# A change to a kernel

A Trainium2 kernel in raw Bass. Each change is traced through the code before it is run; then its result is given, and at the end why.

## The inputs

From the reference program:

~~~python
kernel_name = 'mk_macaron_d1_jaxref_r8_c8e35f'
_drawn_inputs = setup_inputs
def setup_inputs(seed: int=0):
    np.random.seed(seed)
    _w = jnp.asarray
    def _L0_attn_setup():
        import jax, jax.numpy as jnp
        import numpy as np
        DIM = 128
        def _circ_conv(x, key):
            D = x.shape[-1]
            return jnp.fft.irfft(jnp.fft.rfft(x, axis=-1) * jnp.fft.rfft(key), n=D, axis=-1)
        def _circ_corr(x, key):
            D = x.shape[-1]
            return jnp.fft.irfft(jnp.fft.rfft(x, axis=-1) * jnp.conj(jnp.fft.rfft(key)), n=D, axis=-1)
        key = jax.random.key(seed)
        k0, k1, k2 = jax.random.split(key, 3)
        B, T, D = (4, 256, DIM)
        x = jax.random.normal(k0, (B, T, D), dtype=jnp.float32)
        bind_key = jax.random.normal(k1, (D,), dtype=jnp.float32) * 0.02
        unbind_key = jax.random.normal(k2, (D,), dtype=jnp.float32) * 0.02
        gate = jnp.ones((1,), dtype=jnp.float32)
        decay = jnp.asarray(0.9, dtype=jnp.float32)
        return {'x': x, 'bind_key': bind_key, 'unbind_key': unbind_key, 'gate': gate, 'decay': decay}
    _L0_attn_in = _L0_attn_setup()
    def _L0_ffn_setup():
        import jax, jax.numpy as jnp
        import numpy as np
        B, T, C, H, E = (1, 32, 128, 256, 8)
        STD = 0.02
        key = jax.random.key(seed)
        ks = jax.random.split(key, 8)
        f32 = jnp.float32
        return {'x': jax.random.normal(ks[0], (B, T, C), f32), 'up': jax.random.normal(ks[1], (E, H, C), f32) * STD, 'gate': jax.random.normal(ks[2], (E, H, C), f32) * STD, 'down': jax.random.normal(ks[3], (E, C, H), f32) * STD, 'router': jax.random.normal(ks[4], (E, C), f32) * STD, 'w_up_s': jax.random.normal(ks[5], (H, C), f32) * STD, 'w_gate_s': jax.random.normal(ks[6], (H, C), f32) * STD, 'w_down_s': jax.random.normal(ks[7], (C, H), f32) * STD}
    _L0_ffn_in = _L0_ffn_setup()
    _d = {'L0_attn_x': _L0_attn_in['x'], 'L0_attn_bind_key': _L0_attn_in['bind_key'], 'L0_attn_unbind_key': _L0_attn_in['unbind_key'], 'L0_attn_gate': _L0_attn_in['gate'], 'L0_attn_decay': _L0_attn_in['decay'], 'L0_ffn_up': _L0_ffn_in['up'], 'L0_ffn_gate': _L0_ffn_in['gate'], 'L0_ffn_down': _L0_ffn_in['down'], 'L0_ffn_router': _L0_ffn_in['router'], 'L0_ffn_w_up_s': _L0_ffn_in['w_up_s'], 'L0_ffn_w_gate_s': _L0_ffn_in['w_gate_s'], 'L0_ffn_w_down_s': _L0_ffn_in['w_down_s']}
    _x0 = _d['L0_attn_x']
    _d['L0_attn_x'] = jax.random.normal(jax.random.fold_in(jax.random.key(seed), 1), (16, 256, 128), dtype=_x0.dtype)
    del _x0
    return _d
def setup_inputs(seed=0):
    import zlib
    import numpy as np
    out = dict(_drawn_inputs(seed))
    spreads = {}
    factors = {'L0_ffn_up': 8.0,
     'L0_ffn_gate': 8.0,
     'L0_ffn_down': 8.0,
     'L0_ffn_router': 8.0,
     'L0_ffn_w_up_s': 8.0,
     'L0_ffn_w_gate_s': 8.0,
     'L0_ffn_w_down_s': 8.0}
    for name, (base, spread) in spreads.items():
        noise = np.random.default_rng([zlib.crc32(name.encode()), seed]).standard_normal(out[name].shape)
        drawn = base * np.exp(spread * noise) if base else spread * noise
        out[name] = jnp.asarray(drawn.astype(out[name].dtype))
    for name, factor in factors.items():
        out[name] = (out[name] * factor).astype(out[name].dtype)
    return out
~~~

## The kernel

This version passes the check below. Parts that the changes do not touch are left out, as marked.

~~~python
from contextlib import ExitStack
import concourse.bass as bass
from concourse import mybir
ALU = mybir.AluOpType
ACT = mybir.ActivationFunctionType
AX = mybir.AxisListType
F32 = mybir.dt.float32
BF16 = mybir.dt.bfloat16
I32 = mybir.dt.int32
P = 128
C = 128
E = 8
SHARED = E
H = 256
HH = H // P
B, T = 16, 256
N = B * T
NT = N // P
TPG = 4
G = NT // TPG
GC = TPG * P
ROW = C + 4
CAP = N + P
X_LOADS = ((0, 1), (1, 2), (2, 4), (4, G))
AHEAD = 3
NB = NT + E - 1
NBL = NB + 1
BU = 8
PAIRS = NBL // 2
LOADS = NBL // BU
WR = 4
AHEAD_UP = 3
AHEAD_DOWN = 2
DUMP = N + E * P
PADS_SP = 5
EPS = 1e-05
DOWN = HH
SHARED_PARTS = [(0, 0)] + [part for g in range(G) for part in ((g, 1), (g + 1, 0), (g, DOWN)) if part[0] < G]
PER_STEP = 2
EARLY = PER_STEP * (G - 1)
LATE = EARLY + 5
ROUTE_STEPS = 7
RSTD_STEPS = 2
N_CONST = 9
N_TABLE_CONST = 5 + BU
def build(nc, x_in, gu_in, dn_in, router_in, bind_in, unbind_in, gate_in, decay_in, out):
    x_dram = x_in.rearrange("b t c -> (b t) c").rearrange("(i p) c -> p i c", p=P)
    out_dram = out.rearrange("b t c -> (b t) c").rearrange("(i p) c -> p i c", p=P)
    dispatched = nc.dram_tensor("dispatched", [E * CAP, ROW], F32, kind="Internal")
    returned = nc.dram_tensor("returned", [DUMP * (E + 1), C], F32, kind="Internal")
    returned_tiles = returned[0:N, :].rearrange("(i p) c -> p i c", p=P)
    with ExitStack() as ctx:
        def sb(name, shape, dt=F32):
            return ctx.enter_context(nc.sbuf_tensor(name, shape, dt))
        def sem(name):
            return ctx.enter_context(nc.semaphore(name))
        gu = sb("gu", [P, E + 1, 2 * H])
        dn = sb("dn", [P, E + 1, HH, C])
        routerT = sb("routerT", [P, E])
        ident = sb("ident", [P, P])
        before = sb("before", [P, P], BF16)
# ... lines 62 to 67 left out
        block_dump = sb("block_dump", [P, NBL])
        minus_half = sb("minus_half", [P, TPG])
        minus_one = sb("minus_one", [P, TPG])
        pads = sb("pads", [P, E, ROW])
        hank_b = sb("hank_b", [P, P])
        hank_u = sb("hank_u", [P, P])
        mix = sb("mix", [P, C])
# ... lines 75 to 95 left out
        pad_row = sb("pad_row", [P, E], I32)
        n_up = sb("n_up", [P, E], I32)
        n_blk = sb("n_blk", [P, E], I32)
        blk = sb("blk", [P, E])
# ... lines 100 to 102 left out
        real_blk = sb("real_blk", [P, NBL])
# ... lines 104 to 106 left out
        blk_from = sb("blk_from", [P, NBL])
        unused = sb("unused", [P, E])
        to_replica = sb("to_replica", [P, NBL], I32)
# ... lines 110 to 112 left out
        tab_row = sb("tab_row", [P, NBL], I32)
        sg = sb("sg", [P, HH, GC])
        hs = sb("hs", [P, 2, HH, GC])
        xs = sb("xs", [P, NBL, ROW])
        token = sb("token", [P, NBL], I32)
        xsT = sb("xsT", [P, 2, 2, P])
        eg = sb("eg", [P, WR, H])
        eh = sb("eh", [P, WR, H])
        wgu = sb("wgu", [P, WR, 2 * H])
        wdn = sb("wdn", [P, WR, HH * C])
        ey = sb("ey", [P, NBL, C])
        back = ey
        bank = [ctx.enter_context(nc.psum_tensor(f"bank{i}", [P, GC], F32)) for i in range(8)]
        tp = {"f": bank[0], "a": bank[1]}
# ... lines 127 to 129 left out
        LOG, RANK, TOT = slice(0, TPG * E), slice(TPG * E, 2 * TPG * E), slice(2 * TPG * E, (2 * TPG + 1) * E)
# ... lines 131 to 155 left out
        pad_sent = sem("pad_sent")
        back_in = [sem(f"back_in{k}") for k in range(G)]
        x1_done = sem("x1_done")
        scan_done, mixed = sem("scan_done"), sem("mixed")
        selfed, x2_done = sem("selfed"), sem("x2_done")
        blk_in = [sem(f"blk_in{b}") for b in range(NBL)]
        blk_out = sem("blk_out")
        blk_tok = sem("blk_tok")
        blk_turn, blk_xT = sem("blk_turn"), sem("blk_xT")
        blk_wgu = sem("blk_wgu")
        blk_gu, blk_silu, blk_mul = sem("blk_gu"), sem("blk_silu"), sem("blk_mul")
        blk_dn, blk_y = sem("blk_dn"), sem("blk_y")
        x3_done, stored = sem("x3_done"), sem("stored")
        block = ctx.enter_context(nc.Block())
        def tiles(buf, k):
            return buf[:, k * TPG:(k + 1) * TPG, :]
        def cols(buf, k):
            return buf[:, k * TPG:(k + 1) * TPG]
        def tile(buf, i):
            return buf[:, bass.ds(i, 1), :].rearrange("p a c -> p (a c)")
        def by_tile(ap):
            return ap.rearrange("p (t e) -> p t e", t=TPG)
        def valid(k):
            return 0 <= k < G
        def steps(body, ahead):
            for k in range(-ahead, G):
                body(k)
        def parts_at(k, i):
            return SHARED_PARTS[PER_STEP * (k - 1) + i:][:1] if 1 <= k < G else []
        def parts_done(last, down):
            return sum((part == DOWN) == down for g, part in SHARED_PARTS[:last])
        def expert_of(digits, b):
            return digits >> 3 * (b % BU) & E - 1
        def y_of(b):
            return bank[2 + b % 2][:, 0:C]
        def load_digits(eng, i):
            return eng.value_load(tab_exp[0:1, i:i + 1], min_val=0, max_val=E ** BU - 1)
        def send_pads(eng, experts):
            for e in experts:
                row = eng.value_load(pad_row[0:1, e:e + 1], min_val=0, max_val=E * CAP - P)
                eng.dma_start(dispatched[bass.ds(row, P), :], pads[:, e, :]).then_inc(pad_sent, 16)
        def wait_pos(eng, s, value):
            if value > 0:
                eng.wait_ge(s, value)
        @block.sync
        def _(sp):
            def load_x(i):
                lo, hi = X_LOADS[i]
                sp.dma_start(xres[:, lo * TPG:hi * TPG, :], x_dram[:, lo * TPG:hi * TPG, :]).then_inc(x_in[i], 16)
            load_x(0)
            load_x(1)
            sp.dma_start(routerT[:], router_in).then_inc(router_ready, 16)
            sp.dma_start(gu[:, SHARED, :], gu_in[:, SHARED, :]).then_inc(shared_in, 16)
            sp.dma_start(dn[:, SHARED, :, :], dn_in[:, SHARED, :, :]).then_inc(shared_in, 16)
            load_x(2)
            for key, hank in ((bind_in, hank_b), (unbind_in, hank_u)):
                windows = bass.AP(key.tensor, 0, [[1, P], [1, P]])
                sp.dma_start(hank[:], windows).then_inc(small_in, 16)
            sp.dma_start(gate[:], gate_in.partition_broadcast(P)).then_inc(small_in, 16)
            sp.dma_start(decay[:, 0:1], decay_in.partition_broadcast(P)).then_inc(small_in, 16)
            load_x(3)
            sp.dma_start(gu[:, 0:E, :], gu_in[:, 0:E, :]).then_inc(experts_in, 16)
            sp.dma_start(dn[:, 0:E, :, :], dn_in[:, 0:E, :, :]).then_inc(experts_in, 16)
            def block_row(b):
                return sp.value_load(tab_row[0:1, b:b + 1], min_val=0, max_val=E * CAP - P)
            sp.wait_ge(table_const, N_TABLE_CONST)
            for f in range(2):
                sp.wait_ge(pads_at, f + 1)
                send_pads(sp, range(0, PADS_SP))
                sp.wait_ge(table_ready, f + 1)
                rows = [block_row(b) for b in range(2)]
                sp.wait_ge(pad_sent, 16 * E * (f + 1))
                sp.wait_ge(sent, 16 * NT * (f + 1))
                for b in range(NBL):
                    row = rows[b] if b < 2 else block_row(b)
                    sp.dma_start(xs[:, b, :], dispatched[bass.ds(row, P), :]).then_inc(blk_in[b], 16)
                sp.wait_ge(blk_out, 16 * NB * (f + 1))
                for k in range(G):
                    sp.dma_start(tiles(back, k),
                                 returned_tiles[:, k * TPG:(k + 1) * TPG, :]).then_inc(back_in[k], 16)
            sp.wait_ge(stored, 16 * G)
        @block.gpsimd
        def _(pool):
            chained = [0]
            small = dict(allow_small_or_imprecise_dtypes=True)
            def chain(ins):
                chained[0] += 1
                ins.then_inc(const_chain, 1)
                pool.wait_ge(const_chain, chained[0])
# ... lines 245 to 263 left out
            def scatter(f, k):
                pool.wait_ge(slotted, f * G + k + 1)
                for i in range(k * TPG, (k + 1) * TPG):
                    nc.gpsimd.indirect_dma_start(
                        dispatched[:, :], bass.IndirectOffsetOnAxis(slot[:, i:i + 1], 0),
                        xn[:, i, :], None, bounds_check=last_row).then_inc(sent, 16)
            def first_ffn(k):
                if valid(k + AHEAD):
                    rstd("f", k + AHEAD, k + AHEAD)
                if valid(k):
                    scatter(0, k)
            def middle(k):
                if valid(k + 4):
                    rstd("a", k + 4, k + 4)
                if valid(k + 2):
                    rstd("f", G + k + 2, k + 2)
                if valid(k):
                    scatter(1, k)
            def experts(f):
                def tokens(pair):
                    pool.wait_ge(blk_turn, f * PAIRS + pair + 1)
                    two = slice(2 * pair, 2 * pair + 2)
                    nc.gpsimd.tensor_tensor(token[:, two], xs[:, two, C].bitcast(I32), to_replica[:, two],
                                            ALU.add).then_inc(blk_tok, 1)
                def send(b):
                    pool.wait_ge(blk_tok, f * PAIRS + b // 2 + 1)
                    pool.wait_ge(blk_y, f * NB + b + 1)
                    nc.gpsimd.indirect_dma_start(
                        returned[:, :], bass.IndirectOffsetOnAxis(token[:, b:b + 1], 0),
                        ey[:, b, :], None, bounds_check=last_back).then_inc(blk_out, 16)
                pool.wait_ge(table_ready, f + 1)
                tokens(0)
                for b in range(NB):
                    if b % 2 == 0 and b + 2 < NBL:
                        tokens(b // 2 + 1)
                    send(b)
            pool.wait_ge(const_made, 3)
            first_ffn(-AHEAD)
            nc.gpsimd.memset(xn[:, :, C + 1:ROW], 0.0).then_inc(const_made, 1)
            chain(nc.gpsimd.memset(ones[:], 1.0))
            nc.gpsimd.affine_select(out=before[:], in_=ones[:], compare_op=ALU.is_gt, fill=0.0, base=0,
                                    pattern=[[1, P]], channel_multiplier=-1).then_inc(const_made, 1)
            nc.gpsimd.iota(by_tile(prefer[:]), [[0, TPG], [-1, E]], base=E, channel_multiplier=0,
                           **small).then_inc(const_made, 1)
            nc.gpsimd.iota(region[:], [[CAP // P, E]], base=0, channel_multiplier=0, **small).then_inc(const_made, 1)
            nc.gpsimd.memset(chosen[:, 0, TPG, :], 0.0).then_inc(const_made, 1)
            for k in range(1 - AHEAD, 1):
                first_ffn(k)
            nc.gpsimd.iota(pad_base[:], [[CAP, E]], base=0, channel_multiplier=0, **small).then_inc(table_const, 1)
            nc.gpsimd.iota(block_no[:], [[1, NBL]], base=0, channel_multiplier=0, **small).then_inc(table_const, 1)
            nc.gpsimd.iota(block_dump[:], [[DUMP, NBL]], base=0, channel_multiplier=0,
                           **small).then_inc(table_const, 1)
            for u in range(BU):
                nc.gpsimd.memset(digit[:, u:u + 1], float(E ** u)).then_inc(table_const, 1)
            chain(nc.gpsimd.memset(upto[:], 1.0))
            nc.gpsimd.affine_select(out=upto[:], in_=upto[:], compare_op=ALU.is_ge, fill=0.0, base=0,
                                    pattern=[[1, E], [-1, E]], channel_multiplier=0).then_inc(table_const, 1)
            chain(nc.gpsimd.memset(pads[:], 0.0))
            nc.gpsimd.iota(pads[:, :, C:C + 1].bitcast(I32), [[P, E], [0, 1]], base=N, channel_multiplier=1,
                           **small).then_inc(table_const, 1)
            for k in range(1, G):
                first_ffn(k)
# ... lines 326 to 329 left out
        def _(act):
            def norm(kind, n, k, dst, at):
                act.wait_ge(rstd_done[kind], (n + 1) * RSTD_STEPS)
                for t in range(TPG):
                    i = k * TPG + t
                    nc.scalar.activation(dst[:, at * TPG + t, 0:C], xres[:, i, :], ACT.Identity,
                                         bias=shift[kind][:, i:i + 1],
                                         scale=scale[kind][:, i:i + 1]).then_inc(normed[kind], 1)
            def add_self(k):
                act.wait_ge(normed["a"], (k + 1) * TPG)
                for i in range(k * TPG, (k + 1) * TPG):
                    last = nc.scalar.activation(xres[:, i, :], xres[:, i, :], ACT.Identity,
                                                bias=shift["a"][:, i:i + 1], scale=scale_more[:, i:i + 1])
                last.then_inc(selfed, 1)
            def evac_rows(n):
                act.wait_ge(turned["f"], n + 1)
                wait_pos(act, gu_done, (n - G + 1) * HH)
                nc.scalar.activation(xnT[:, n % G, :], tp["f"][:], ACT.Copy).then_inc(xnT_ready, 1)
            def shared(f, g, part):
                if part < HH:
                    silu_half(f * G + g, part)
            def silu_half(n, h):
                act.wait_ge(gu_done, n * HH + h + 1)
                wait_pos(act, mult_done, (n - 1) * HH + h + 1)
                nc.scalar.activation(sg[:, h, :], g_ps[h][:], ACT.Silu).then_inc(silu_done, 1)
            def front(f, k):
                n = f * G + k
                if valid(k):
                    evac_rows(n)
                if f == 1 and valid(k + 2):
                    add_self(k + 2)
                if valid(k + 1):
                    norm("f", n + 1, k + 1, xn, k + 1)
                for g, part in parts_at(k, 0):
                    shared(f, g, part)
                if f == 1 and valid(k + 3):
                    wait_pos(act, turned["a"], k + 2)
                    norm("a", k + 3, k + 3, xa, (k + 3) % 2)
                for g, part in parts_at(k, 1):
                    shared(f, g, part)
                if k == G - 1:
                    act.wait_ge(pads_at, f + 1)
                    send_pads(act, range(PADS_SP, E))
            digits = [None]
            def copy_up(b):
                if b % BU == 0:
                    digits[0] = load_digits(act, b // BU)
                nc.scalar.activation(wgu[:, b % WR, :], tile(gu, expert_of(digits[0], b)),
                                     ACT.Copy).then_inc(blk_wgu, 1)
            def before_experts(f):
                for g, part in SHARED_PARTS[EARLY:LATE - 1]:
                    shared(f, g, part)
                wait_pos(act, blk_gu, f * NB)
                act.wait_ge(experts_in, 16 * 2)
                act.wait_ge(table_ready, f + 1)
                for b in range(AHEAD_UP):
                    copy_up(b)
                shared(f, *SHARED_PARTS[LATE - 1])
            def experts(f):
                def evac_pair(pair):
                    act.wait_ge(blk_turn, f * PAIRS + pair + 1)
                    nc.scalar.activation(xsT[:, pair % 2, :, :],
                                         bank[pair % 2][:, 0:2 * P].rearrange("p (s c) -> p s c", s=2),
                                         ACT.Copy).then_inc(blk_xT, 1)
                def silu(b):
                    act.wait_ge(blk_gu, f * NB + b + 1)
                    nc.scalar.activation(eg[:, b % WR, :], bank[4 + b % WR][:, 0:H], ACT.Silu).then_inc(blk_silu, 1)
                evac_pair(0)
                silu(0)
                for b in range(NB):
                    if b + 1 < NB:
                        silu(b + 1)
                    if b == 0:
                        evac_pair(1)
                    if b + AHEAD_UP < NB:
                        copy_up(b + AHEAD_UP)
                    if b % 2 and b + 3 < NBL:
                        evac_pair((b + 3) // 2)
            def first_ffn(k):
                front(0, k)
                if k == 0:
                    act.wait_ge(small_in, 16 * 4)
                    nc.scalar.activation(decay[:, 1:2], decay[:, 0:1], ACT.Tanh, scale=0.5).then_inc(tanh_done, 1)
            nc.scalar.preload_act_table(ACT.Silu)
# ... lines 414 to 427 left out
        def _(dve):
            def stats_of(kind, n, k):
                wait_pos(dve, stats[kind], n)
                for t in range(TPG):
                    moments(kind, k, t)
                aggregate(kind, n, k)
            def moments(kind, k, t):
                nc.vector.bn_stats(st[kind][:, t, :], xres[:, k * TPG + t, :]).then_inc(bn_done[kind], 1)
# ... lines 436 to 445 left out
            def add_half(k, what, done):
                nc.vector.scalar_tensor_tensor(out=tiles(xres, k), in0=what, scalar=0.5, in1=tiles(xres, k),
                                               op0=ALU.mult, op1=ALU.add).then_inc(done, 1)
            def add_back(f, k, done):
                dve.wait_ge(back_in[k], 16 * (f + 1))
                dve.wait_ge(half_done, f * G + k + 1)
                add_half(k, tiles(back, k), done)
            def scan(k):
                dve.wait_ge(turned["a"], k + 1)
                wait_pos(dve, mixed, k - 1)
                nc.vector.tensor_tensor_scan(scanned[:, k % 2, :], keep[:], tp["a"][:], 0.0, ALU.mult,
                                             ALU.add).then_inc(scan_done, 1)
            def add_retrieved(k):
                dve.wait_ge(mixed, k + 1)
                dve.wait_ge(selfed, k + 1)
                nc.vector.tensor_tensor(tiles(xres, k), by_tile(tp["a"][:]), tiles(xres, k),
                                        ALU.add).then_inc(x2_done, 1)
                dve.wait_ge(x2_done, k + 1)
            def shared(f, g, part):
                if part < HH:
                    mult(f * G + g, part)
                else:
                    add_shared(f * G + g, g)
            def mult(n, h):
                dve.wait_ge(silu_done, n * HH + h + 1)
                wait_pos(dve, down_done, n - 1)
                nc.vector.tensor_tensor(hs[:, n % 2, h, :], sg[:, h, :], u_ps[h][:], ALU.mult).then_inc(mult_done, 1)
            def add_shared(n, k):
                dve.wait_ge(down_done, n + 1)
                add_half(k, by_tile(o_ps[:]), half_done)
            def choose(n, q, kind, m, k):
                step = [0]
                def link(ins):
                    step[0] += 1
                    ins.then_inc(route, 1)
                    if valid(k) and step[0] <= TPG:
                        moments(kind, k, step[0] - 1)
                    dve.wait_ge(route, n * ROUTE_STEPS + step[0])
# ... lines 484 to 498 left out
            def place_rows(n, k, q):
                dve.wait_ge(ranked, n + 1)
                wait_pos(dve, slotted, n)
                nc.vector.tensor_tensor(place[:], by_tile(rt[:, RANK]), chosen[:, q, 0:TPG, :],
                                        ALU.mult).then_inc(route, 1)
                dve.wait_ge(route, (n + 1) * ROUTE_STEPS)
                with nc.allow_low_precision("whole numbers"):
                    nc.vector.tensor_reduce(cols(slot, k), place[:], AX.X, ALU.add).then_inc(slotted, 1)
            def front(f, k):
                n, q = f * G + k, k % 2
                kind, later = ("f", k + AHEAD) if f == 0 else ("a", k + 4)
                if f == 0 and valid(later):
                    load = [i for i, (lo, hi) in enumerate(X_LOADS) if lo <= later < hi][0]
                    dve.wait_ge(x_in[load], 16)
                if valid(k):
                    choose(n, q, kind, later, later)
                elif f == 0 and valid(later):
                    stats_of(kind, later, later)
                for g, part in parts_at(k, 0):
                    shared(f, g, part)
                if f == 1 and valid(k + 2):
                    add_retrieved(k + 2)
                    stats_of("f", n + 2, k + 2)
                if valid(k):
                    place_rows(n, k, q)
                if k == G - 1:
                    pads_behind(f)
                for g, part in parts_at(k, 1):
                    shared(f, g, part)
            def before_experts(f):
                block_experts()
                tables()
                for g, part in SHARED_PARTS[EARLY:LATE - 1]:
                    shared(f, g, part)
                first_weights(f)
                shared(f, *SHARED_PARTS[LATE - 1])
            def add_first(k):
                if valid(k + 4):
                    add_back(0, k + 4, x1_done)
                    dve.wait_ge(x1_done, k + 5)
                    if k < 0:
                        stats_of("a", k + 4, k + 4)
            def middle(k):
                if valid(k + 2):
                    scan(k + 2)
                add_first(k)
                front(1, k)
                if k < -2:
                    shared(0, *SHARED_PARTS[k + 2])
            def pads_behind(f):
                dve.wait_ge(totals, f + 1)
                if f == 0:
                    dve.wait_ge(table_const, N_TABLE_CONST)
                wait_pos(dve, table_ready, f)
                nc.vector.tensor_tensor(pad_row[:], rt[:, TOT], pad_base[:], ALU.add).then_inc(pads_at, 1)
            tab_steps = [0]
            def link(ins):
                tab_steps[0] += 1
                ins.then_inc(tabs, 1)
                dve.wait_ge(tabs, tab_steps[0])
            def block_experts():
                tot = rt[:, TOT]
                link(nc.vector.tensor_scalar(n_up[:], tot, float(P - 1), None, ALU.add))
                link(nc.vector.tensor_scalar(n_blk[:], n_up[:], P.bit_length() - 1, None, ALU.logical_shift_right))
                link(nc.vector.tensor_copy(blk[:], n_blk[:]))
                link(nc.vector.tensor_tensor(blk_upto[:], upto[:], blk[:].unsqueeze(1).to_broadcast([P, E, E]),
                                             ALU.mult))
                link(nc.vector.tensor_reduce(blk_end[:], blk_upto[:], AX.X, ALU.add))
                link(nc.vector.tensor_scalar(last_blk[:], blk_end[:, E - 1:E], -1.0, None, ALU.add))
                link(nc.vector.tensor_scalar(real_blk[:], block_no[:], last_blk[:], None, ALU.min))
                link(nc.vector.tensor_tensor(past[:], real_blk[:].unsqueeze(2).to_broadcast([P, NBL, E]),
                                             blk_end[:].unsqueeze(1).to_broadcast([P, NBL, E]), ALU.is_ge))
                link(nc.vector.tensor_reduce(blk_exp[:], past[:], AX.X, ALU.add))
                link(nc.vector.tensor_scalar(unused[:], blk[:], float(-P), float(CAP), ALU.mult, ALU.add))
            def tables():
                link(nc.vector.tensor_tensor(past_n[:], past[:], unused[:].unsqueeze(1).to_broadcast([P, NBL, E]),
                                             ALU.mult))
                link(nc.vector.tensor_reduce(blk_from[:], past_n[:], AX.X, ALU.add))
                link(nc.vector.scalar_tensor_tensor(out=to_replica[:], in0=real_blk[:], scalar=float(-DUMP),
                                                    in1=block_dump[:], op0=ALU.mult, op1=ALU.add))
                link(nc.vector.tensor_tensor(packed[:], blk_exp[:].rearrange("p (j s) -> p j s", s=BU),
                                             digit[:].unsqueeze(1).to_broadcast([P, LOADS, BU]), ALU.mult))
                with nc.allow_low_precision("whole numbers below 2 ** 24"):
                    link(nc.vector.tensor_reduce(tab_exp[:], packed[:], AX.X, ALU.add))
                nc.vector.scalar_tensor_tensor(out=tab_row[:], in0=real_blk[:], scalar=float(P), in1=blk_from[:],
                                               op0=ALU.mult, op1=ALU.add).then_inc(table_ready, 1)
            digits = [None]
            def copy_down(b):
                if b % BU == 0:
                    digits[0] = load_digits(dve, b // BU)
                nc.vector.tensor_copy(wdn[:, b % WR, :], tile(dn[:].rearrange("p e h c -> p e (h c)"),
                                                              expert_of(digits[0], b)))
            def first_weights(f):
                wait_pos(dve, blk_dn, f * NB)
                dve.wait_ge(experts_in, 16 * 2)
                dve.wait_ge(table_ready, f + 1)
                for b in range(AHEAD_DOWN):
                    copy_down(b)
            def experts(f):
                def mul(b):
                    dve.wait_ge(blk_silu, f * NB + b + 1)
                    nc.vector.tensor_tensor(eh[:, b % WR, :], eg[:, b % WR, :], bank[4 + b % WR][:, H:2 * H],
                                            ALU.mult).then_inc(blk_mul, 1)
                def evac_y(b):
                    dve.wait_ge(blk_dn, f * NB + b + 1)
                    nc.vector.tensor_copy(ey[:, b, :], y_of(b)).then_inc(blk_y, 1)
                mul(0)
                for b in range(NB):
                    if b > 0:
                        evac_y(b - 1)
                    if b + 1 < NB:
                        mul(b + 1)
                    if b + AHEAD_DOWN < NB:
                        copy_down(b + AHEAD_DOWN)
                evac_y(NB - 1)
# ... lines 614 to 624 left out
            def first_ffn(k):
                front(0, k)
                if k == 2:
                    prepare_attention()
# ... lines 629 to 644 left out
        def _(pe):
            def turn(kind, n, src, at, free):
                wait_pos(pe, free, n)
                for t in range(TPG):
                    pe.wait_ge(normed[kind], n * TPG + t + 1)
                    last = nc.tensor.transpose(tp[kind][:, t * P:(t + 1) * P], src[:, at * TPG + t, 0:C], ident[:])
                last.then_inc(turned[kind], 1)
            def shared(f, g, part):
                n = f * G + g
                if part < HH:
                    gate_up(n, g, part)
                else:
                    down(n)
            def gate_up(n, g, h):
                pe.wait_ge(xnT_ready, n + 1)
                wait_pos(pe, mult_done, (n - 1) * HH + h + 1)
                for ps, at in ((g_ps[h], h * P), (u_ps[h], H + h * P)):
                    last = nc.tensor.matmul(ps[:], gu[:, SHARED, at:at + P], xnT[:, g, :], start=True, stop=True)
                last.then_inc(gu_done, 1)
# ... lines 664 to 671 left out
            def front(f, k):
                n, q = f * G + k, k % 2
                if n == 1:
                    pe.wait_ge(shared_in, 16 * 2)
                for g, part in parts_at(k, 0):
                    shared(f, g, part)
                if valid(k):
                    if n == 0:
                        pe.wait_ge(router_ready, 16)
                        pe.wait_ge(const_made, N_CONST)
                    pe.wait_ge(xnT_ready, n + 1)
                    wait_pos(pe, route, n * ROUTE_STEPS)
                    for t in range(TPG):
                        last = nc.tensor.matmul(rt[:, t * E:(t + 1) * E], xnT[:, k, t * P:(t + 1) * P], routerT[:],
                                                start=True, stop=True)
                    last.then_inc(logits, 1)
                if f == 1 and valid(k + 2):
                    pe.wait_ge(scan_done, k + 3)
                    for t in range(TPG):
                        last = nc.tensor.matmul(tp["a"][:, t * C:(t + 1) * C], scanned[:, q, t * P:(t + 1) * P],
                                                mix[:], start=True, stop=True)
                    last.then_inc(mixed, 1)
                for g, part in parts_at(k, 1):
                    shared(f, g, part)
                if valid(k + 1):
                    turn("f", n + 1, xn, k + 1, xnT_ready)
                if valid(k):
                    pe.wait_ge(route, n * ROUTE_STEPS + ROUTE_STEPS - 1)
                    if k == G - 1:
                        count_all()
                    ranks = by_tile(rt[:, RANK])
                    nc.tensor.matmul(ranks, before[:], chosen[:, q, 0:TPG, :], start=True, stop=False)
                    for t in range(TPG - 1):
                        nc.tensor.matmul(ranks[:, t + 1:TPG, :], ones[:],
                                         chosen[:, q, t:t + 1, :].to_broadcast([P, TPG - 1 - t, E]),
                                         start=False, stop=False)
                    nc.tensor.matmul(ranks, ones[:], chosen[:, q, TPG:TPG + 1, :].to_broadcast([P, TPG, E]),
                                     start=False, stop=False)
                    nc.tensor.matmul(ranks, ones[:], region[:].unsqueeze(1).to_broadcast([P, TPG, E]),
                                     start=False, stop=True).then_inc(ranked, 1)
                if f == 1 and valid(k + 3):
                    turn("a", k + 3, xa, 1 - q, x2_done)
            def count_all():
                nc.tensor.matmul(rt[:, TOT], ones[:], chosen[:, G % 2, TPG, :], start=True,
                                 stop=True).then_inc(totals, 1)
            def experts(f):
                def turn_pair(pair):
                    for t in range(2):
                        pe.wait_ge(blk_in[2 * pair + t], (f + 1) * 16)
                        last = nc.tensor.transpose(bank[pair % 2][:, t * P:(t + 1) * P], xs[:, 2 * pair + t, 0:C],
                                                   ident[:])
                    last.then_inc(blk_turn, 1)
                def gate_up_block(b):
                    if b % 2 == 0:
                        pe.wait_ge(blk_xT, f * PAIRS + b // 2 + 1)
                    if b % 2 or b < AHEAD_UP:
                        pe.wait_ge(blk_wgu, f * NB + b + 1)
                    for i in range(2 * HH):
                        last = nc.tensor.matmul(bank[4 + b % WR][:, i * P:(i + 1) * P],
                                                wgu[:, b % WR, i * P:(i + 1) * P], xsT[:, b // 2 % 2, b % 2, :],
                                                start=True, stop=True)
                    last.then_inc(blk_gu, 1)
                def down_block(b):
                    pe.wait_ge(blk_mul, f * NB + b + 1)
                    for h in range(HH):
                        last = nc.tensor.matmul(y_of(b), eh[:, b % WR, h * P:(h + 1) * P],
                                                wdn[:, b % WR, h * C:(h + 1) * C],
                                                start=(h == 0), stop=(h == HH - 1))
                    last.then_inc(blk_dn, 1)
                pe.wait_ge(table_ready, f + 1)
                turn_pair(0)
                pe.wait_ge(half_done, f * G + parts_done(LATE, down=True))
                pe.wait_ge(mult_done, f * G * HH + parts_done(LATE, down=False))
                gate_up_block(0)
                for b in range(NB):
                    if b + 1 < NB:
                        gate_up_block(b + 1)
                    if b == 0:
                        turn_pair(1)
                    else:
                        down_block(b - 1)
                    if b % 2 and b + 3 < NBL:
                        turn_pair((b + 3) // 2)
                down_block(NB - 1)
                pe.wait_ge(blk_y, (f + 1) * NB)
            def first_ffn(k):
                front(0, k)
                if k == 1:
                    pe.wait_ge(small_in, 16 * 4)
                    nc.tensor.matmul(tp["a"][:, 0:C], hank_u[:], hank_b[:], start=True, stop=True).then_inc(mix_raw, 1)
            pe.wait_ge(const_made, 1)
            steps(first_ffn, 1)
            for g, part in SHARED_PARTS[EARLY:LATE]:
# ... lines 765 to 776 left out
def kernel(L0_attn_x, L0_attn_bind_key, L0_attn_unbind_key, L0_attn_gate, L0_attn_decay, L0_ffn_up, L0_ffn_gate,
# ... lines 778 to 781 left out
    def a(x):
        return np.asarray(x)
    gates = np.concatenate([a(L0_ffn_gate), a(L0_ffn_w_gate_s)[None]], 0)
    ups = np.concatenate([a(L0_ffn_up), a(L0_ffn_w_up_s)[None]], 0)
    gu = np.concatenate([gates, ups], 1).transpose(2, 0, 1)
# ... lines 787 to 800 left out
    ins = [nc.dram_tensor("in_" + name, v.shape, mybir.dt.from_np(v.dtype), kind="ExternalInput").ap()
           for name, v in arrays.items()]
    out = nc.dram_tensor("out", (B, T, C), F32, kind="ExternalOutput").ap()
# ... lines 804 to 807 left out
~~~

## The check

Each version is built for the chip and then run in the instruction-level simulator with its race detector on. The run must end, and the outputs must be finite and agree with the reference within bounds. A version can fail by a data race, a semaphore race, a deadlock, NaN or inf, wrong values, a read of memory that it has not written, or a refusal by the build. The simulator fills memory that was never written with NaN and refuses most reads of bytes that still belong to an earlier tile.

## Change 1, to the kernel above

~~~diff
--- before.py
+++ after.py
@@ -20,18 +20,20 @@
 G = NT // TPG
 GC = TPG * P
 ROW = C + 4
-CAP = N + P
+SUB = 2
+BW = SUB * P
+CAP = N + BW
 X_LOADS = ((0, 1), (1, 2), (2, 4), (4, G))
 AHEAD = 3
-NB = NT + E - 1
+NB = N // BW + E - 1
 NBL = NB + 1
 BU = 8
-PAIRS = NBL // 2
 LOADS = NBL // BU
 WR = 4
+RING = 2
 AHEAD_UP = 3
 AHEAD_DOWN = 2
-DUMP = N + E * P
+DUMP = N + E * BW
 PADS_SP = 5
 EPS = 1e-05
 DOWN = HH
@@ -68,7 +70,7 @@
         block_dump = sb("block_dump", [P, NBL])
         minus_half = sb("minus_half", [P, TPG])
         minus_one = sb("minus_one", [P, TPG])
-        pads = sb("pads", [P, E, ROW])
+        pads = sb("pads", [P, E, SUB, ROW])
         hank_b = sb("hank_b", [P, P])
         hank_u = sb("hank_u", [P, P])
         mix = sb("mix", [P, C])
@@ -113,14 +115,14 @@
         tab_row = sb("tab_row", [P, NBL], I32)
         sg = sb("sg", [P, HH, GC])
         hs = sb("hs", [P, 2, HH, GC])
-        xs = sb("xs", [P, NBL, ROW])
-        token = sb("token", [P, NBL], I32)
-        xsT = sb("xsT", [P, 2, 2, P])
-        eg = sb("eg", [P, WR, H])
-        eh = sb("eh", [P, WR, H])
+        xs = sb("xs", [P, NB, SUB, ROW])
+        token = sb("token", [P, NB, SUB], I32)
+        xsT = sb("xsT", [P, RING, BW])
+        eg = sb("eg", [P, RING, HH, BW])
+        eh = sb("eh", [P, RING, HH, BW])
         wgu = sb("wgu", [P, WR, 2 * H])
         wdn = sb("wdn", [P, WR, HH * C])
-        ey = sb("ey", [P, NBL, C])
+        ey = sb("ey", [P, NB * SUB, C])
         back = ey
         bank = [ctx.enter_context(nc.psum_tensor(f"bank{i}", [P, GC], F32)) for i in range(8)]
         tp = {"f": bank[0], "a": bank[1]}
@@ -158,7 +160,7 @@
         x1_done = sem("x1_done")
         scan_done, mixed = sem("scan_done"), sem("mixed")
         selfed, x2_done = sem("selfed"), sem("x2_done")
-        blk_in = [sem(f"blk_in{b}") for b in range(NBL)]
+        blk_in = [sem(f"blk_in{b}") for b in range(NB)]
         blk_out = sem("blk_out")
         blk_tok = sem("blk_tok")
         blk_turn, blk_xT = sem("blk_turn"), sem("blk_xT")
@@ -175,6 +177,8 @@
             return buf[:, bass.ds(i, 1), :].rearrange("p a c -> p (a c)")
         def by_tile(ap):
             return ap.rearrange("p (t e) -> p t e", t=TPG)
+        def by_half(ap):
+            return ap[:].rearrange("p (h t) -> p h t", h=HH)
         def valid(k):
             return 0 <= k < G
         def steps(body, ahead):
@@ -187,13 +191,19 @@
         def expert_of(digits, b):
             return digits >> 3 * (b % BU) & E - 1
         def y_of(b):
-            return bank[2 + b % 2][:, 0:C]
+            return bank[2 + b % RING]
+        def gate_of(b):
+            return bank[4 + 2 * (b % RING)]
+        def up_of(b):
+            return bank[5 + 2 * (b % RING)]
+        def block_at(row):
+            return dispatched[bass.ds(row, BW), :].rearrange("(p s) c -> p s c", s=SUB)
         def load_digits(eng, i):
             return eng.value_load(tab_exp[0:1, i:i + 1], min_val=0, max_val=E ** BU - 1)
         def send_pads(eng, experts):
             for e in experts:
-                row = eng.value_load(pad_row[0:1, e:e + 1], min_val=0, max_val=E * CAP - P)
-                eng.dma_start(dispatched[bass.ds(row, P), :], pads[:, e, :]).then_inc(pad_sent, 16)
+                row = eng.value_load(pad_row[0:1, e:e + 1], min_val=0, max_val=E * CAP - BW)
+                eng.dma_start(block_at(row), pads[:, e, :, :]).then_inc(pad_sent, 16)
         def wait_pos(eng, s, value):
             if value > 0:
                 eng.wait_ge(s, value)
@@ -217,7 +227,7 @@
             sp.dma_start(gu[:, 0:E, :], gu_in[:, 0:E, :]).then_inc(experts_in, 16)
             sp.dma_start(dn[:, 0:E, :, :], dn_in[:, 0:E, :, :]).then_inc(experts_in, 16)
             def block_row(b):
-                return sp.value_load(tab_row[0:1, b:b + 1], min_val=0, max_val=E * CAP - P)
+                return sp.value_load(tab_row[0:1, b:b + 1], min_val=0, max_val=E * CAP - BW)
             sp.wait_ge(table_const, N_TABLE_CONST)
             for f in range(2):
                 sp.wait_ge(pads_at, f + 1)
@@ -226,10 +236,10 @@
                 rows = [block_row(b) for b in range(2)]
                 sp.wait_ge(pad_sent, 16 * E * (f + 1))
                 sp.wait_ge(sent, 16 * NT * (f + 1))
-                for b in range(NBL):
+                for b in range(NB):
                     row = rows[b] if b < 2 else block_row(b)
-                    sp.dma_start(xs[:, b, :], dispatched[bass.ds(row, P), :]).then_inc(blk_in[b], 16)
-                sp.wait_ge(blk_out, 16 * NB * (f + 1))
+                    sp.dma_start(xs[:, b, :, :], block_at(row)).then_inc(blk_in[b], 16)
+                sp.wait_ge(blk_out, 16 * SUB * NB * (f + 1))
                 for k in range(G):
                     sp.dma_start(tiles(back, k),
                                  returned_tiles[:, k * TPG:(k + 1) * TPG, :]).then_inc(back_in[k], 16)
@@ -280,22 +290,23 @@
                 if valid(k):
                     scatter(1, k)
             def experts(f):
-                def tokens(pair):
-                    pool.wait_ge(blk_turn, f * PAIRS + pair + 1)
-                    two = slice(2 * pair, 2 * pair + 2)
-                    nc.gpsimd.tensor_tensor(token[:, two], xs[:, two, C].bitcast(I32), to_replica[:, two],
+                def tokens(b):
+                    pool.wait_ge(blk_turn, f * NB + b + 1)
+                    nc.gpsimd.tensor_tensor(token[:, b, :], xs[:, b, :, C].bitcast(I32),
+                                            to_replica[:, b:b + 1].to_broadcast([P, SUB]),
                                             ALU.add).then_inc(blk_tok, 1)
                 def send(b):
-                    pool.wait_ge(blk_tok, f * PAIRS + b // 2 + 1)
+                    pool.wait_ge(blk_tok, f * NB + b + 1)
                     pool.wait_ge(blk_y, f * NB + b + 1)
-                    nc.gpsimd.indirect_dma_start(
-                        returned[:, :], bass.IndirectOffsetOnAxis(token[:, b:b + 1], 0),
-                        ey[:, b, :], None, bounds_check=last_back).then_inc(blk_out, 16)
+                    for t in range(SUB):
+                        nc.gpsimd.indirect_dma_start(
+                            returned[:, :], bass.IndirectOffsetOnAxis(token[:, b, t:t + 1], 0),
+                            ey[:, b * SUB + t, :], None, bounds_check=last_back).then_inc(blk_out, 16)
                 pool.wait_ge(table_ready, f + 1)
                 tokens(0)
                 for b in range(NB):
-                    if b % 2 == 0 and b + 2 < NBL:
-                        tokens(b // 2 + 1)
+                    if b + 1 < NB:
+                        tokens(b + 1)
                     send(b)
             pool.wait_ge(const_made, 3)
             first_ffn(-AHEAD)
@@ -319,7 +330,7 @@
             nc.gpsimd.affine_select(out=upto[:], in_=upto[:], compare_op=ALU.is_ge, fill=0.0, base=0,
                                     pattern=[[1, E], [-1, E]], channel_multiplier=0).then_inc(table_const, 1)
             chain(nc.gpsimd.memset(pads[:], 0.0))
-            nc.gpsimd.iota(pads[:, :, C:C + 1].bitcast(I32), [[P, E], [0, 1]], base=N, channel_multiplier=1,
+            nc.gpsimd.iota(pads[:, :, :, C].bitcast(I32), [[BW, E], [1, SUB]], base=N, channel_multiplier=SUB,
                            **small).then_inc(table_const, 1)
             for k in range(1, G):
                 first_ffn(k)
@@ -374,8 +385,9 @@
             def copy_up(b):
                 if b % BU == 0:
                     digits[0] = load_digits(act, b // BU)
-                nc.scalar.activation(wgu[:, b % WR, :], tile(gu, expert_of(digits[0], b)),
-                                     ACT.Copy).then_inc(blk_wgu, 1)
+                copied = nc.scalar.activation(wgu[:, b % WR, :], tile(gu, expert_of(digits[0], b)), ACT.Copy)
+                if b < AHEAD_UP:
+                    copied.then_inc(blk_wgu, 1)
             def before_experts(f):
                 for g, part in SHARED_PARTS[EARLY:LATE - 1]:
                     shared(f, g, part)
@@ -386,25 +398,22 @@
                     copy_up(b)
                 shared(f, *SHARED_PARTS[LATE - 1])
             def experts(f):
-                def evac_pair(pair):
-                    act.wait_ge(blk_turn, f * PAIRS + pair + 1)
-                    nc.scalar.activation(xsT[:, pair % 2, :, :],
-                                         bank[pair % 2][:, 0:2 * P].rearrange("p (s c) -> p s c", s=2),
-                                         ACT.Copy).then_inc(blk_xT, 1)
+                def evac_rows_of(b):
+                    act.wait_ge(blk_turn, f * NB + b + 1)
+                    nc.scalar.activation(xsT[:, b % RING, :], bank[b % RING][:, 0:BW], ACT.Copy).then_inc(blk_xT, 1)
                 def silu(b):
                     act.wait_ge(blk_gu, f * NB + b + 1)
-                    nc.scalar.activation(eg[:, b % WR, :], bank[4 + b % WR][:, 0:H], ACT.Silu).then_inc(blk_silu, 1)
-                evac_pair(0)
+                    nc.scalar.activation(eg[:, b % RING, :, :], by_half(gate_of(b)), ACT.Silu).then_inc(blk_silu, 1)
+                evac_rows_of(0)
+                evac_rows_of(1)
                 silu(0)
+                evac_rows_of(2)
                 for b in range(NB):
                     if b + 1 < NB:
                         silu(b + 1)
-                    if b == 0:
-                        evac_pair(1)
                     if b + AHEAD_UP < NB:
                         copy_up(b + AHEAD_UP)
-                    if b % 2 and b + 3 < NBL:
-                        evac_pair((b + 3) // 2)
+                        evac_rows_of(b + AHEAD_UP)
             def first_ffn(k):
                 front(0, k)
                 if k == 0:
@@ -558,8 +567,8 @@
                 dve.wait_ge(tabs, tab_steps[0])
             def block_experts():
                 tot = rt[:, TOT]
-                link(nc.vector.tensor_scalar(n_up[:], tot, float(P - 1), None, ALU.add))
-                link(nc.vector.tensor_scalar(n_blk[:], n_up[:], P.bit_length() - 1, None, ALU.logical_shift_right))
+                link(nc.vector.tensor_scalar(n_up[:], tot, float(BW - 1), None, ALU.add))
+                link(nc.vector.tensor_scalar(n_blk[:], n_up[:], BW.bit_length() - 1, None, ALU.logical_shift_right))
                 link(nc.vector.tensor_copy(blk[:], n_blk[:]))
                 link(nc.vector.tensor_tensor(blk_upto[:], upto[:], blk[:].unsqueeze(1).to_broadcast([P, E, E]),
                                              ALU.mult))
@@ -569,7 +578,7 @@
                 link(nc.vector.tensor_tensor(past[:], real_blk[:].unsqueeze(2).to_broadcast([P, NBL, E]),
                                              blk_end[:].unsqueeze(1).to_broadcast([P, NBL, E]), ALU.is_ge))
                 link(nc.vector.tensor_reduce(blk_exp[:], past[:], AX.X, ALU.add))
-                link(nc.vector.tensor_scalar(unused[:], blk[:], float(-P), float(CAP), ALU.mult, ALU.add))
+                link(nc.vector.tensor_scalar(unused[:], blk[:], float(-BW), float(CAP), ALU.mult, ALU.add))
             def tables():
                 link(nc.vector.tensor_tensor(past_n[:], past[:], unused[:].unsqueeze(1).to_broadcast([P, NBL, E]),
                                              ALU.mult))
@@ -580,7 +589,7 @@
                                              digit[:].unsqueeze(1).to_broadcast([P, LOADS, BU]), ALU.mult))
                 with nc.allow_low_precision("whole numbers below 2 ** 24"):
                     link(nc.vector.tensor_reduce(tab_exp[:], packed[:], AX.X, ALU.add))
-                nc.vector.scalar_tensor_tensor(out=tab_row[:], in0=real_blk[:], scalar=float(P), in1=blk_from[:],
+                nc.vector.scalar_tensor_tensor(out=tab_row[:], in0=real_blk[:], scalar=float(BW), in1=blk_from[:],
                                                op0=ALU.mult, op1=ALU.add).then_inc(table_ready, 1)
             digits = [None]
             def copy_down(b):
@@ -597,11 +606,12 @@
             def experts(f):
                 def mul(b):
                     dve.wait_ge(blk_silu, f * NB + b + 1)
-                    nc.vector.tensor_tensor(eh[:, b % WR, :], eg[:, b % WR, :], bank[4 + b % WR][:, H:2 * H],
+                    nc.vector.tensor_tensor(eh[:, b % RING, :, :], eg[:, b % RING, :, :], by_half(up_of(b)),
                                             ALU.mult).then_inc(blk_mul, 1)
                 def evac_y(b):
                     dve.wait_ge(blk_dn, f * NB + b + 1)
-                    nc.vector.tensor_copy(ey[:, b, :], y_of(b)).then_inc(blk_y, 1)
+                    nc.vector.tensor_copy(ey[:, b * SUB:(b + 1) * SUB, :],
+                                          y_of(b)[:, 0:SUB * C].rearrange("p (t c) -> p t c", t=SUB)).then_inc(blk_y, 1)
                 mul(0)
                 for b in range(NB):
                     if b > 0:
@@ -715,43 +725,46 @@
                 nc.tensor.matmul(rt[:, TOT], ones[:], chosen[:, G % 2, TPG, :], start=True,
                                  stop=True).then_inc(totals, 1)
             def experts(f):
-                def turn_pair(pair):
-                    for t in range(2):
-                        pe.wait_ge(blk_in[2 * pair + t], (f + 1) * 16)
-                        last = nc.tensor.transpose(bank[pair % 2][:, t * P:(t + 1) * P], xs[:, 2 * pair + t, 0:C],
-                                                   ident[:])
+                def turn_block(b):
+                    pe.wait_ge(blk_in[b], (f + 1) * 16)
+                    for t in range(SUB):
+                        last = nc.tensor.transpose(bank[b % RING][:, t * P:(t + 1) * P], xs[:, b, t, 0:C], ident[:])
                     last.then_inc(blk_turn, 1)
                 def gate_up_block(b):
-                    if b % 2 == 0:
-                        pe.wait_ge(blk_xT, f * PAIRS + b // 2 + 1)
-                    if b % 2 or b < AHEAD_UP:
-                        pe.wait_ge(blk_wgu, f * NB + b + 1)
-                    for i in range(2 * HH):
-                        last = nc.tensor.matmul(bank[4 + b % WR][:, i * P:(i + 1) * P],
-                                                wgu[:, b % WR, i * P:(i + 1) * P], xsT[:, b // 2 % 2, b % 2, :],
-                                                start=True, stop=True)
+                    pe.wait_ge(blk_xT, f * NB + b + 1)
+                    if b < AHEAD_UP:
+                        pe.wait_ge(blk_wgu, f * AHEAD_UP + b + 1)
+                    wait_pos(pe, blk_mul, f * NB + b - RING + 1 if b >= RING else 0)
+                    for ps, at in ((gate_of(b), 0), (up_of(b), H)):
+                        for h in range(HH):
+                            last = nc.tensor.matmul(ps[:, h * BW:(h + 1) * BW],
+                                                    wgu[:, b % WR, at + h * P:at + (h + 1) * P], xsT[:, b % RING, :],
+                                                    start=True, stop=True)
                     last.then_inc(blk_gu, 1)
                 def down_block(b):
-                    pe.wait_ge(blk_mul, f * NB + b + 1)
-                    for h in range(HH):
-                        last = nc.tensor.matmul(y_of(b), eh[:, b % WR, h * P:(h + 1) * P],
-                                                wdn[:, b % WR, h * C:(h + 1) * C],
-                                                start=(h == 0), stop=(h == HH - 1))
+                    if b + RING >= NB:
+                        pe.wait_ge(blk_mul, f * NB + b + 1)
+                    for t in range(SUB):
+                        for h in range(HH):
+                            last = nc.tensor.matmul(y_of(b)[:, t * C:(t + 1) * C],
+                                                    eh[:, b % RING, h, t * P:(t + 1) * P],
+                                                    wdn[:, b % WR, h * C:(h + 1) * C],
+                                                    start=(h == 0), stop=(h == HH - 1))
                     last.then_inc(blk_dn, 1)
                 pe.wait_ge(table_ready, f + 1)
-                turn_pair(0)
+                turn_block(0)
                 pe.wait_ge(half_done, f * G + parts_done(LATE, down=True))
                 pe.wait_ge(mult_done, f * G * HH + parts_done(LATE, down=False))
+                turn_block(1)
                 gate_up_block(0)
+                turn_block(2)
                 for b in range(NB):
                     if b + 1 < NB:
                         gate_up_block(b + 1)
-                    if b == 0:
-                        turn_pair(1)
-                    else:
+                    if b > 0:
                         down_block(b - 1)
-                    if b % 2 and b + 3 < NBL:
-                        turn_pair((b + 3) // 2)
+                    if b + AHEAD_UP < NB:
+                        turn_block(b + AHEAD_UP)
                 down_block(NB - 1)
                 pe.wait_ge(blk_y, (f + 1) * NB)
             def first_ffn(k):
~~~

### Trace

1. Hunks in order.
   - Constants: SUB=2, BW=256, CAP=4352, NB=16+7=23, NBL=24, LOADS=3, RING=2, DUMP=6144. PAIRS is gone.
   - Buffers: `pads`, `xs`, `token`, `xsT`, `eg`, `eh` and `ey` are reshaped; `blk_in` becomes 23 semaphores.
   - Helpers: `by_half`, `y_of` (banks 2,3), `gate_of` (4,6), `up_of` (5,7), `block_at`, `send_pads`.
   - SP: row bounds, 23 loads, `blk_out` target.
   - Pool: `tokens` and two scatters per block; pad iota.
   - ACT: `blk_wgu` only for the first three copies, `evac_rows_of` per block.
   - DVE: table constants, `mul`, `evac_y`.
   - PE: `turn_block`, `gate_up_block`, `down_block`, loop order.

2. Block count. The sum of ceil(tot/256) is at most floor((4096+8*255)/256)=23=NB. NBL=24 divides by BU=8, so `packed` is [3,8]. Digit loads come at b=0,8,16, indices 0..2, inside `tab_exp`. `BW.bit_length() - 1`=8, so `n_blk`=(tot+255)>>8.

3. Row arithmetic. `unused`=CAP-256*blk, and `tab_row`=256*real_blk plus the `unused` of passed experts, which gives e*4352+256*(block within e). `region` steps CAP//P=34, and 128 rows of ones make 4352. The largest value, 238, stays exact even in bf16. Pads cover e*CAP+tot to +255, at most e*CAP+4351. Could a block read unwritten rows? It ends at or before tot+255 in its region, and every such row is a token or a pad.

4. Tokens. The pad iota gives 4096+256e+s+2p, unique, with maximum 4096+1792+1+254=6143 < DUMP. `block_at` uses row 2p+s on both store and load, and [128,2,132] matches on both sides. Replicas: at least 16 real blocks exist, so b-real_blk ≤ 22-15=7. The offset reaches replica 7 of 9 in `returned`. Real tokens stay below 4096 in replica 0, which the return load reads. `last_row` and `last_back` are defined in omitted lines.

5. SBUF. Growth is `pads` 4224, `xs` 24288-21120=3168, `ey` 23552-20480=3072, `token` 24 bytes, less shrinking tables, about 9 KiB. `xsT`, `eg` and `eh` keep 2048, 4096 and 4096 bytes. The total cannot be formed from the printed lines; the visible large buffers leave room below about 208 KiB.

6. Turn and evacuation. PE order is T0, T1, GU0, T2, then per b: GU(b+1), D(b-1), T(b+3). Does T2 overwrite bank 0 while ACT reads block 0? GU0 waited `blk_xT` ≥1, so no. In general T(b+3) overwrites block b+1's bank after GU(b+1) waited `blk_xT` ≥ b+2. T1 writes bank 1, last used for the attention work. It follows the `half_done` and `mult_done` waits, which DVE meets after its readers of `tp["a"]`; in f=1 `add_retrieved` also precedes them. `prepare_attention` is omitted, but its call at k==2 precedes the later shared parts.

7. `xsT` ring of two. `evac_rows_of(2)` overwrites slot 0, read by GU0; it follows `silu(0)`, which waited `blk_gu` ≥1. `evac_rows_of(b+3)` overwrites the slot of b+1 after `silu(b+1)` waited `blk_gu` ≥ b+2. At b=19 the last is block 22. Both conditions stop at NB, so 23 turns meet 23 evacuations.

8. `wgu` with fewer increments. For b<3, PE waits f*3+b+1, matching three increments per pass. For b=3 the copy precedes `evac_rows_of(3)` on ACT, and GU3 waits `blk_xT` ≥4. The PSUM page calls ScalarE's queue strict FIFO, and engine-attached updates fire on completion. This covers the writes without their own increment. Slot reuse: `copy_up(b+3)` replaces block b-1, read before `silu(b+1)`'s wait is met.

9. Gate/up banks. GU(b) waits `blk_mul` ≥ f*23+b-1 for b≥2. For GU2 that is 1: `mul(0)` has read bank 5 and had waited for `silu(0)`, which read bank 4. GU22 waits 21, meaning `mul(20)`. Pass 1's GU0 and GU1 follow the final wait `blk_y` ≥23. No PE write meets an ACT or DVE read in one bank. `silu` and `mul` use different banks of the pair.

10. Does `down_block` lose its wait? D0 follows GU2, which waited 1=`mul(0)`. D(b-1) follows GU(b+1), which waited b. D20 follows GU22 (wait 21). D21 and D22 meet b+2≥23 and wait 22 and 23 themselves. The removed wait is covered everywhere.

11. `eg`, `eh`, `wdn`, y banks.
   - `silu(b+1)` overwrites `eg` of b-1 after GU(b+1), which waited for `mul(b-1)`.
   - `mul(b+1)` overwrites `eh` of b-1 after `evac_y(b-1)` waited `blk_dn` ≥ b.
   - `copy_down(b+2)` reuses block b-2's slot, also behind that wait; it precedes `mul(b+2)` on DVE's FIFO, which D(b+2) observes.
   - D(b) overwrites y of b-2; `mul(b)` follows `evac_y(b-2)` on DVE, and D(b) comes after `mul(b)` is seen.

12. Accumulation. In `down_block` t=0 runs h=0 then h=1, then t=1 starts in the same bank. The PSUM page says a starting matmul clears bits, not data; t=0 is complete, so nothing is lost. The gate halves are single matmuls. Outputs are 256 columns, in one bank.

13. Shapes. Gate output is [hidden 128, tokens 256] per half; `by_half` matches `[P, HH, BW]`. Down takes hidden×tokens as lhsT and hidden×C as rhs, giving tokens×C. Columns at 0 and H match gates then ups. `mul` has one PSUM input, legal for VectorE. Pool's add is all int32 in SBUF.

14. Deadlock by hand. T0, T1, evac 0 and 1, GU0, `silu(0)`, T2, evac 2, GU1, T3, GU2 (needs `mul(0)`), D0, T4. ACT then does `silu(1)`, `copy_up(3)`, evac 3; DVE does `mul(1)`, `evac_y(0)`. GU3 needs evac 3 and `mul(1)`, both ready. GU4 needs evac 4, behind `silu(2)` from GU2. The last trip drains.

15. Pool and SP. `tokens` runs 23 times per pass, and `send(b)` waits `blk_tok` ≥ b+1. Two scatters of 16 each give 736 per pass=16*2*23, the SP target. Only then does SP load into `back`=`ey` (32 of 46 tiles). The next pass's `xs` loads and token writes follow that total as well.

16. Weighing. No fault remains in the printed lines. The riskiest new access is D(b) reading `eh` with its own wait removed; `wait_pos(pe, blk_mul, f * NB + b - RING + 1 if b >= RING else 0)` two blocks ahead closes it, with the tail condition for D21 and D22. The residual risk lies in the omitted bounds and the builder's handling of the new patterns. The forecast is a pass.

Verdict before the run: it passes the check (chance of passing: 87 in 100).

### Result

The version passed the check. It also gave the right result on a Trainium2 chip.

## Why change 1 passed

A near version failed with a data race:

~~~text
RaceCondition: Single-core race (core 0)
READ(wgu) without proper synchronization with prior op WRITE(wgu) which is Activation instruction #67, but this READ is only synchronized with Activation instructions through #66.
Prior Instruction I-1583 : ACT Activation out=[dt.float32@wgu_set+1536:[[2048, 128], [1, 512]]] in=[dt.float32@gu_set:R[Activation_tmp_1581][[4608, 128], [1, 512]], 0, 1, 0] func=ActivationFunctionType.Copy  update:S[blk_wgu]++1
[cut]
~~~

From that version to this one:

~~~diff
--- before.py
+++ after.py
@@ -386,6 +386,7 @@
                 if b % BU == 0:
                     digits[0] = load_digits(act, b // BU)
-                nc.scalar.activation(wgu[:, b % WR, :], tile(gu, expert_of(digits[0], b)),
-                                     ACT.Copy).then_inc(blk_wgu, 1)
+                copied = nc.scalar.activation(wgu[:, b % WR, :], tile(gu, expert_of(digits[0], b)), ACT.Copy)
+                if b < AHEAD_UP:
+                    copied.then_inc(blk_wgu, 1)
             def before_experts(f):
                 for g, part in SHARED_PARTS[EARLY:LATE - 1]:
@@ -412,6 +413,6 @@
                         silu(b + 1)
                     if b + AHEAD_UP < NB:
+                        copy_up(b + AHEAD_UP)
                         evac_rows_of(b + AHEAD_UP)
-                        copy_up(b + AHEAD_UP)
             def first_ffn(k):
                 front(0, k)
@@ -733,5 +734,5 @@
                     pe.wait_ge(blk_xT, f * NB + b + 1)
                     if b < AHEAD_UP:
-                        pe.wait_ge(blk_wgu, f * NB + b + 1)
+                        pe.wait_ge(blk_wgu, f * AHEAD_UP + b + 1)
                     wait_pos(pe, blk_mul, f * NB + b - RING + 1 if b >= RING else 0)
                     for ps, at in ((gate_of(b), 0), (up_of(b), H)):
~~~

The easiest place to break is the read of `wgu` in `gate_up_block`. From block 3 on, `if b < AHEAD_UP:` drops the `blk_wgu` wait, so the ACT order that matters there comes from `pe.wait_ge(blk_xT, f * NB + b + 1)`; the `blk_mul` wait reaches ACT only through `silu(b-2)`, which ACT issues before block b's copy. That covers the weight copy only because `copy_up(b + AHEAD_UP)` stands before `evac_rows_of(b + AHEAD_UP)` on ACT. The PSUM page calls ScalarE strict FIFO and says engine-attached updates fire on completion, so block 3's `blk_xT` increment comes after its copy.

The near version had these two calls reversed. `blk_xT` then vouched only for the evacuation, and the copy came after it. The message fits: `I-1583` writes `wgu_set+1536`, which is 3 * 512, slot 3 of `WR`=4. It is Activation instruction #67, while the read is synchronized only through #66. Likely #67 is `copy_up(3)`, #66 is `evac_rows_of(3)` and the reader is block 3's gate/up matmul; the printed part does not name the block. The copy did increment `blk_wgu`, but PE did not wait on it for that block. The deciding rule comes from the code order plus the FIFO statement of the page, and the message confirms it.

The trace in hindsight. The forecast was right. Step 8 decided it: it rests block 3's copy on standing ahead of `evac_rows_of(3)` on ACT and on the `blk_xT` ≥4 wait, the order whose reversal raced. Step 16 ranked the `eh` read as riskier; its cover recounts correctly, GU22 waiting 21 and the last two down blocks 22 and 23. Step 4 left `last_row` and `last_back` to omitted lines, step 5 guessed the SBUF room, and step 6 leaned on the omitted `prepare_attention`. The pass settles the space, the bounds and the builder's acceptance of the new patterns for this check; the chip result was also right.

To carry over. When a consumer drops its wait on one producer and relies on a later semaphore from the same in-order engine, check for every trip without the old wait that the unsignalled write is issued before the instruction that increments the semaphore still waited on.
